# A change to a kernel

A Trainium2 kernel in Tile. Each change is traced through the code before it is run; then its result is given, and at the end why.

## The inputs

From the reference program:

~~~python
kernel_name = 'mk_conv_attn_hybrid_d4_conv_nhwc128_9c205d'
~~~

The reference program's inputs, by name, type and shape:

~~~text
x: float32 [8, 56, 56, 128]
L0_conv_w_in: float32 [128, 128]
L0_conv_b_in: float32 [128]
L0_conv_dw_w: float32 [128, 1, 3, 3]
L0_conv_dw_b: float32 [128]
L0_conv_bn_g: float32 [128]
L0_conv_bn_b: float32 [128]
L0_conv_bn_m: float32 [128]
L0_conv_bn_v: float32 [128]
L0_conv_w_off: float32 [128, 72]
L0_conv_b_off: float32 [72]
L0_conv_w_msk: float32 [128, 36]
L0_conv_b_msk: float32 [36]
L0_conv_w_out: float32 [128, 128]
L0_conv_b_out: float32 [128]
L0_conv_ln1_g: float32 [128]
L0_conv_ln1_b: float32 [128]
L0_conv_w_fc1: float32 [128, 512]
L0_conv_b_fc1: float32 [512]
L0_conv_w_fc2: float32 [512, 128]
L0_conv_b_fc2: float32 [128]
L0_conv_ln2_g: float32 [128]
L0_conv_ln2_b: float32 [128]
L0_conv_gamma1: float32 [128]
L0_conv_gamma2: float32 [128]
L2_attn_W_k: float32 [128, 128]
L2_attn_W_q: float32 [128, 128]
L2_attn_W_v: float32 [128, 128]
L2_attn_W_o: float32 [128, 128]
L2_ffn_gate_w: float32 [64, 128]
L2_ffn_gate_b: float32 [64]
L2_ffn_weight1: float32 [64, 129, 512]
L2_ffn_weight2: float32 [64, 513, 128]
L3_attn_w_in: float32 [384, 128]
L3_attn_w_out: float32 [128, 128]
L3_attn_b_out: float32 [128]
L3_attn_ln_w: float32 [128]
L3_ffn_gate_w: float32 [64, 128]
L3_ffn_gate_b: float32 [64]
L3_ffn_weight1: float32 [64, 129, 512]
L3_ffn_weight2: float32 [64, 513, 128]
~~~

## The kernel

This version passes the check below. Parts that the changes do not touch are left out, as marked.

~~~python
from contextlib import ExitStack
import concourse.bass as bass
import concourse.tile as tile
from concourse import mybir
from concourse._compat import with_exitstack
from concourse.masks import make_identity
F32 = mybir.dt.float32
I32 = mybir.dt.int32
U32 = mybir.dt.uint32
AF = mybir.ActivationFunctionType
ALU = mybir.AluOpType
AX = mybir.AxisListType
PSUM = bass.MemoryType.PSUM
DRAM = bass.MemoryType.DRAM
NB, IH, IW, C = 8, 56, 56, 128
S = IH * IW
T = 112
NT = S // T
GT = 4
NG = NT // GT
QC = GT * T
KT = -(-S // 128)
PW = IW + 2
GRP, NP, CG = 4, 9, 32
GP = GRP * NP
NPOS = (PW - 2) * PW + PW - 1
PT = -(-NPOS // 128)
XPAD = PT * 128 + PW + 2
VW = IW + 4
PH, PX, NX = 7, 4, 14
SW = PX + 4
KP = (PH + 4) * SW
R4 = 4 * C
WB, WCOLS, WSTEP, WITER, WEPS = 64, NB * S * C // 64, 9, 5, 0.01
WHALF = WCOLS // 2
HD, DK = 8, 16
H3, D3 = 4, 32
E, HID, EG = 64, 512, 4
AHEAD = 4
# ... lines 40 to 45 stand in the diff
    pass
def make_consts(tc, pool):
    nc = tc.nc
    k = Consts()
    k.ident = pool.tile([128, 128], F32, name="ident")
    make_identity(nc, k.ident)
    k.eps = pool.tile([128, 1], F32, name="eps_col")
    nc.vector.memset(k.eps, EPS)
    k.mhalf = pool.tile([128, 32], F32, name="mhalf")
    nc.vector.memset(k.mhalf, -0.5)
    k.ones = pool.tile([1, 128], F32, name="ones_row")
    nc.vector.memset(k.ones, 1.0)
    k.expert = pool.tile([128, E], F32, name="expert")
    nc.vector.tensor_tensor(k.expert, k.ident[:, :E], k.ident[:, E:], ALU.add)
    return k
def row_bc(nc, pool, ap, parts, name):
    t = pool.tile([parts, ap.shape[-1]], F32, name=name)
    nc.sync.dma_start(t, ap.partition_broadcast(parts))
    return t
def col(nc, pool, ap, name):
    n = ap.shape[0] // 128
    t = pool.tile([128, n], F32, name=name)
    with nc.allow_non_contiguous_dma(reason="a small vector over the partitions"):
        nc.sync.dma_start(t, ap.rearrange("(n p) -> p n", p=128))
    return t
def norm_stats(nc, k, pool, x, n, tag):
    st = pool.tile([T, n, 6], F32, tag=tag + "st", name=tag + "st")
    mv = pool.tile([T, n, 2], F32, tag=tag + "mv", name=tag + "mv")
    rs = pool.tile([T, n], F32, tag=tag + "rs", name=tag + "rs")
    for i in range(n):
        nc.vector.bn_stats(st[:, i], x[:, i])
        nc.vector.bn_aggr(mv[:, i], st[:, i])
    nc.scalar.activation(rs, mv[:, :, 1], AF.Sqrt, bias=k.eps[:T])
    nc.vector.reciprocal(rs, rs)
    return mv, rs
def normalize(nc, out, x, mv, rs, i):
    nc.vector.tensor_scalar(
        out, x, mv[:, i, 0:1], rs[:, i : i + 1], ALU.subtract, ALU.mult
    )
def transpose_group(nc, k, ps, tag, dst, src, copy):
    p = ps.tile([128, GT, T], F32, tag=tag, name="p_tr")
    for i in range(GT):
        nc.tensor.transpose(p[:, i, :], src[:, i, :], k.ident[:T, :T])
    copy(dst, p.rearrange("p a b -> p (a b)"))
def conv_layer(tc, k, x, w, z):
    nc = tc.nc
    n_batch = x.shape[0]
    with ExitStack() as ctx:
        cp = ctx.enter_context(tc.tile_pool(name="l0c", bufs=1))
        dp = ctx.enter_context(tc.tile_pool(name="l0d", bufs=1, space=DRAM))
# ... lines 96 to 98 left out
        q.om = dp.tile([n_batch, T, NT, 3 * GP], F32, name="om_d")
        q.strips = dp.tile([n_batch, NX, VW, SW, C], F32, name="strips")
        q.tab = dp.tile([PT * 128 * GRP, 4 * CG], F32, name="tab")
# ... lines 102 to 125 left out
        with ExitStack() as pre:
            ip = pre.enter_context(tc.tile_pool(name="l0i", bufs=1))
            hp = pre.enter_context(tc.tile_pool(name="l0h", bufs=2))
# ... lines 129 to 153 left out
            rows = q.strips.rearrange("n k y s c -> (n k) y (s c)")
# ... lines 155 to 164 left out
            for i in range(2):
                xp = ip.tile([C, PW, PW], F32, name=f"xp{i}")
                nc.gpsimd.memset(xp, 0.0)
                images.append(xp)
            for n in range(n_batch):
# ... lines 170 to 173 left out
                xp = images[n % 2]
# ... lines 175 to 207 left out
                acc = hp.tile([C, IH, IW], F32, name="acc")
# ... lines 209 to 258 left out
        taken = nc.values_load(near[0:1, 0:1], min_val=0, max_val=1)
# ... lines 260 to 275 left out
def advance(gens, n=1):
    for g in list(gens[:n]):
        try:
            next(g)
        except StopIteration:
            gens.remove(g)
def sample_near(tc, k, q, n_batch):
    nc = tc.nc
    with ExitStack() as ctx:
        bp = ctx.enter_context(tc.tile_pool(name="snb", bufs=1))
        op = ctx.enter_context(tc.tile_pool(name="sno", bufs=1))
        xp = ctx.enter_context(tc.tile_pool(name="snx", bufs=3))
        hp = ctx.enter_context(tc.tile_pool(name="snh", bufs=1))
        rp = ctx.enter_context(tc.tile_pool(name="snr", bufs=2))
        wp = ctx.enter_context(tc.tile_pool(name="snw", bufs=2))
# ... lines 291 to 293 left out
        WS = KP * GRP + SW * GRP - (PX - 1) * GRP
# ... lines 295 to 301 left out
        def weights(n):
            nc.gpsimd.memset(windows[:, :, :, : 5 * GRP], 0.0)
            for r0 in range(0, PH, 2):
# ... lines 305 to 328 left out
                for p in range(NP):
                    i, j = p // 3, p % 3
                    pr = rp.tile([T, 2 * PX, 3, 3 * GRP], F32, name="pr")[:, : n_r * PX]
# ... lines 332 to 341 left out
        def turn(t):
            first = t * WS - (t // PX * SW + t % PX) * GRP
# ... lines 344 to 374 left out
        def finish(n, r, xt, zt):
            p = ps.tile([C, QC], F32, tag="m", name="p_y")
            nc.tensor.matmul(
                p,
                q.w_out,
                smp[:, r * GT : (r + 1) * GT].rearrange("p t a -> p (t a)"),
                start=True,
                stop=True,
            )
            yT = wp.tile([C, QC], F32, name="yT")
            nc.scalar.activation(yT, p, AF.Identity, bias=q.b_out)
            yield from mlp(tc, k, q, wp, ps, n, r, yT, xt, zt)
# ... lines 387 to 413 left out
    st = wp.tile([T, GT, 6], F32, name="st")
    mv = wp.tile([T, GT, 2], F32, name="mv")
    rs = wp.tile([T, GT], F32, name="rs")
# ... lines 417 to 477 left out
        bp = ctx.enter_context(tc.tile_pool(name="sab", bufs=1))
        wp = ctx.enter_context(tc.tile_pool(name="saw", bufs=1))
# ... lines 480 to 482 left out
        with tc.tile_pool(name="sac", bufs=1) as tp:
            corner_table(tc, k, q, x, n, tp, ps)
        with tc.tile_pool(name="saa", bufs=1) as tp:
# ... lines 486 to 526 left out
def corner_table(tc, k, q, x, n, bp, ps):
# ... lines 528 to 532 left out
    xp = bp.tile([C, XPAD], F32, name="xp")
# ... lines 534 to 552 left out
    for i in range(PT):
# ... lines 554 to 567 left out
        src = p.rearrange("p c (g d) -> p g c d", g=GRP)
# ... lines 569 to 579 left out
def corners(tc, q, n, bp, idx, wt):
# ... lines 581 to 589 left out
    py = bp.tile([T, 1], F32, name="py")
# ... lines 591 to 619 left out
    at = bp.tile([T, 2, NT, GP], F32, name="at")
# ... lines 621 to 632 left out
    low = bp.tile([T, 2, NT, GP], F32, name="low")
# ... lines 634 to 660 left out
def whiten_layer(tc, k, z, y):
    nc = tc.nc
    n_half = -(-WCOLS // WSTEP) // 2
    first = (0, -WHALF % WSTEP)
# ... lines 665 to 668 left out
    with ExitStack() as ctx:
        bp = ctx.enter_context(tc.tile_pool(name="l1b", bufs=1))
        wp = ctx.enter_context(tc.tile_pool(name="l1w", bufs=3))
# ... lines 672 to 686 left out
        for h in range(2):
            rows = slice(h * WB, (h + 1) * WB)
# ... lines 689 to 730 left out
        sq = bp.tile([WB, WB], F32, name="sq")
# ... lines 732 to 749 left out
        zm = k.ident[:WB, :WB]
        for _ in range(WITER):
# ... lines 752 to 765 left out
        both = bp.tile([2 * WB, 2 * WB], F32, name="both")
        nc.vector.memset(both, 0.0)
        nc.vector.tensor_copy(both[:WB, :WB], dm)
        p = ps2.tile([2 * WB, WB], F32, tag="ns", name="p_low")
        nc.tensor.matmul(p[WB:], k.ident[:WB, :WB], dm, start=True, stop=True)
        nc.vector.tensor_copy(both[WB:, WB:], p[WB:])
        for c in range(0, WHALF, WC):
            nc.vector.tensor_scalar(
                x[:, c : c + WC], x[:, c : c + WC], mean, None, ALU.subtract
            )
            o = wp.tile([2 * WB, WC], F32, name="o")
            for i in range(0, WC, 512):
                p = ps.tile([2 * WB, 512], F32, tag="m", name="p_o")
                nc.tensor.matmul(
                    p, both, x[:, c + i : c + i + 512], start=True, stop=True
# ... lines 781 to 783 left out
                else:
                    nc.scalar.copy(o[:, i : i + 512], p)
            for h in range(2):
                nc.sync.dma_start(
                    yf[:, h * WHALF + c : h * WHALF + c + WC],
                    o[h * WB : (h + 1) * WB],
                )
def load_tokens(nc, dst, src):
    nc.sync.dma_start(dst, src.rearrange("(t p) c -> p t c", p=T))
def norm_and_transpose(nc, k, pool, ps, tag, x, xn, xT):
    mv, rs = norm_stats(nc, k, pool, x, NT, "nt")
    for t in range(NT):
        normalize(nc, xn[:, t], x[:, t], mv, rs, t)
    for g in range(NG):
        transpose_group(
            nc,
            k,
            ps,
            tag,
            xT[:, g * QC : (g + 1) * QC],
            xn[:, g * GT : (g + 1) * GT],
            nc.scalar.copy if g % 2 else nc.vector.tensor_copy,
# ... lines 806 to 812 stand in the diff
        cp = ctx.enter_context(tc.tile_pool(name="akc", bufs=1))
        bp = ctx.enter_context(tc.tile_pool(name="akb", bufs=2))
        ps = ctx.enter_context(tc.tile_pool(name="akp", bufs=6, space=PSUM))
        vas = []
        for i in range(2):
            va = cp.tile([128, 2, KT, 4, 32], F32, name=f"va{i}")
            nc.gpsimd.memset(va, 0.0)
            nc.gpsimd.memset(va[:, :, : KT - 1, :, DK : DK + 1], 1.0)
            nc.gpsimd.memset(va[: S - 128 * (KT - 1), :, KT - 1, :, DK : DK + 1], 1.0)
            vas.append(va)
        tops = cp.tile([128, n_b], F32, name="tops")
        wk = w.wk.rearrange("p h d -> p (h d)")
        for n in range(n_b):
# ... lines 826 to 831 stand in the diff
                nc.vector.bn_stats(st[:, i], t_sb[:, i])
                nc.vector.bn_aggr(mv[:, i], st[:, i])
            rs = rsqrt(nc, k, bp, mv, NT)
            xT = bp.tile([C, S], F32, name="xT")
            for g in range(NG):
                xn = bp.tile([T, GT, C], F32, name="xn")
                for i in range(GT):
                    normalize(nc, xn[:, i], t_sb[:, g * GT + i], mv, rs, g * GT + i)
                transpose_group(
                    nc, k, ps, "m", xT[:, g * QC : (g + 1) * QC], xn, nc.scalar.copy
                )
            kT = bp.tile([128, 2, S], F32, name="kT", bufs=1)
            for g in range(2):
                for c in range(NG):
                    cols = slice(c * QC, (c + 1) * QC)
                    p = ps.tile([128, QC], F32, tag="m", name="p_h")
                    nc.tensor.matmul(
                        p, wk[:, g * 128 : (g + 1) * 128], xT[:, cols], start=True, stop=True
                    )
                    if c % 2:
                        nc.scalar.activation(
                            kT[:, g, cols], p, AF.Identity, bias=w.one16, scale=DK**-0.25
                        )
                    else:
                        nc.vector.tensor_scalar(
                            kT[:, g, cols], p, DK**-0.25, w.one16, ALU.mult, ALU.add
                        )
                nc.sync.dma_start(kT_out[n, g], kT[:, g])
            va = vas[n % 2]
            for t, m in key_tiles():
                p = ps.tile([128, 2, 4, DK], F32, tag="m", name="p_v")
                nc.tensor.matmul(
                    p[:m].rearrange("p g j d -> p (g j d)"),
                    xT[:, t * 128 : t * 128 + m],
# ... lines 866 to 869 left out
                if t % 2:
                    nc.scalar.copy(va[:m, :, t, :, :DK], p[:m])
                else:
                    nc.vector.tensor_copy(va[:m, :, t, :, :DK], p[:m])
            for g in range(2):
                nc.sync.dma_start(va_out[n, g], va[:, g].rearrange("p t j d -> p (t j d)"))
            sq = bp.tile([128, 2 * KT * 4, DK], F32, name="sq", bufs=1)
            v = va.rearrange("p g t j d -> p (g t j) d")[:, :, :DK]
            nc.gpsimd.tensor_tensor(sq, v, v, ALU.mult)
            top = bp.tile([128, 2 * KT * 4], F32, name="top")
            nc.vector.tensor_reduce(top, sq, AX.X, ALU.add)
            nc.vector.tensor_reduce(tops[:, n : n + 1], top, AX.X, ALU.max)
        col = cp.tile([128, 1], F32, name="top_c")
        nc.vector.tensor_reduce(col, tops, AX.X, ALU.max)
        p = ps.tile([1, 128], F32, tag="m", name="p_tc")
        nc.tensor.transpose(p, col, k.ident)
        one = cp.tile([1, 1], F32, name="top_1")
        nc.vector.tensor_reduce(one, p, AX.X, ALU.max)
        p = ps.tile([128, 1], F32, tag="m", name="p_low")
        nc.tensor.matmul(p, k.ones, one, start=True, stop=True)
        nc.vector.tensor_scalar(low, p, -(DK**-0.5), None, ALU.mult)
        nc.vector.tensor_scalar(small, low[:1], -SMALL, None, ALU.is_ge)
        nc.vector.tensor_scalar(low, low, 1.0, None, ALU.subtract)
        nc.vector.tensor_tensor(low, low, w.one16, ALU.mult)
def rsqrt(nc, k, pool, mv, n):
    m = mv.shape[0]
    rs = pool.tile([m, n], F32, name="rs")
# ... lines 897 to 1026 stand in the diff
    nc = tc.nc
    n_b = yv.shape[1]
    with tc.For_i(0, n_b) as n:
        with tc.tile_pool(name="tok1", bufs=1) as tp:
            t = tp.tile([T, NT, C], F32, name="t")
            for h in range(2):
                nc.sync.dma_start(t[h * IW : (h + 1) * IW], yv[h, n])
            with ExitStack() as ctx:
                bp = ctx.enter_context(tc.tile_pool(name="aab", bufs=1))
                wp = ctx.enter_context(tc.tile_pool(name="aaw", bufs=2))
                att = bp.tile([T, NT, C], F32, name="att")
                for g in range(2):
                    attention_any(tc, k, w, kT_in[n, g], va_in[n, g], att, g)
                psm = ctx.enter_context(tc.tile_pool(name="aam", bufs=2, space=PSUM))
                for g in range(NG):
                    tiles = slice(g * GT, (g + 1) * GT)
                    aT = wp.tile([C, QC], F32, name="aT")
                    transpose_group(nc, k, psm, "m", aT, att[:, tiles], nc.scalar.copy)
                    p = psm.tile([T, GT, C], F32, tag="m", name="p_o")
                    for i in range(GT):
                        nc.tensor.matmul(
                            p[:, i], aT[:, i * T : (i + 1) * T], w.wo, start=True, stop=True
                        )
                    nc.vector.tensor_tensor(t[:, tiles], t[:, tiles], p, ALU.add)
            nc.sync.dma_start(t_g[n].rearrange("(t p) c -> p t c", p=T), t)
    with ExitStack() as ctx:
        bp = ctx.enter_context(tc.tile_pool(name="arb", bufs=1))
        wp = ctx.enter_context(tc.tile_pool(name="arw", bufs=2))
        ps = ctx.enter_context(tc.tile_pool(name="arp", bufs=4, space=PSUM))
        for n in range(n_b):
            t = bp.tile([T, NT, C], F32, name="t")
            load_tokens(nc, t, t_g[n])
            nc.sync.dma_start(t_out[n].rearrange("(t p) c -> p t c", p=T), t)
            xT = bp.tile([C, S], F32, name="xT")
            norm_and_transpose(nc, k, wp, ps, "m", t, t, xT)
            pr = bp.tile([E, S], F32, name="pr")
            for c in range(NG):
                cols = slice(c * QC, (c + 1) * QC)
                p = ps.tile([E, QC], F32, tag="m", name="p_g")
                nc.tensor.matmul(p, gate_w, xT[:, cols], start=True, stop=True)
                nc.vector.tensor_scalar(pr[:, cols], p, gate_b, None, ALU.add)
            for _ in choose(nc, k, wp, ps, pr, t_out[n], routes[n], pooled[:, n]):
                pass
def divide(nc, k, wp, psm, av_sb, att, g, c):
    p = psm.tile([T, GT, 4, 32], F32, tag="m", name="p_av")
    for i in range(GT):
        nc.tensor.transpose(
            p[:, i].rearrange("p j d -> p (j d)"),
            av_sb[:, i * T : (i + 1) * T],
            k.ident,
        )
    r = wp.tile([T, GT, 4], F32, name="r")
    nc.vector.reciprocal(r, p[:, :, :, DK])
    nc.vector.tensor_tensor(
        att[:, c * GT : (c + 1) * GT, 64 * g : 64 * g + 64].rearrange(
            "p i (j d) -> p i j d", j=4
        ),
        p[:, :, :, :DK],
        r.unsqueeze(3).to_broadcast([T, GT, 4, DK]),
        ALU.mult,
    )
def attention_any(tc, k, w, kT_in, va_in, att, g):
    nc = tc.nc
    with ExitStack() as ctx:
        bp = ctx.enter_context(tc.tile_pool(name="anb", bufs=1))
        wp = ctx.enter_context(tc.tile_pool(name="anw", bufs=3))
        pss = ctx.enter_context(tc.tile_pool(name="ans", bufs=2, space=PSUM))
        psa = ctx.enter_context(tc.tile_pool(name="ana", bufs=2, space=PSUM))
        psm = ctx.enter_context(tc.tile_pool(name="anm", bufs=2, space=PSUM))
        kT = bp.tile([128, S], F32, name="kT")
        nc.sync.dma_start(kT, kT_in)
        va = bp.tile([128, KT, 4, 32], F32, name="va")
# ... lines 1099 to 1105 left out
        for t in range(NT):
            for j in range(4):
                rows = slice(32 * j, 32 * j + DK)
# ... lines 1109 to 1139 left out
        for c in range(NG):
            av = psa.tile([128, QC], F32, tag="av", name="av")
            for t, m in key_tiles():
                for jj in range(2):
                    s = pss.tile([128, 2, 512], F32, tag="s", name="p_s")
                    for u in range(2):
                        rows = slice(32 * (2 * jj + u), 32 * (2 * jj + u) + 32)
# ... lines 1147 to 1164 left out
            av_sb = wp.tile([128, QC], F32, name="av_sb")
            nc.vector.tensor_copy(av_sb, av)
            divide(nc, k, wp, psm, av_sb, att, g, c)
def choose(nc, k, wp, ps, pr, t_in, route, pooled):
# ... lines 1169 to 1171 left out
    at = wp.tile([E, TOP], U32, name="at")
# ... lines 1173 to 1198 left out
    for _ in range(4):
        yield
    rows = wp.tile([128, NC], I32, name="rows")
# ... lines 1202 to 1205 left out
    for _ in range(4):
        yield
    st = wp.tile([128, NC, 6], F32, name="cst")
    mv = wp.tile([128, NC, 2], F32, name="cmv")
# ... lines 1210 to 1212 left out
    rs = rsqrt(nc, k, wp, mv, NC)
# ... lines 1214 to 1233 left out
class Spread:
    def __init__(self, tc, pool, n_b):
# ... lines 1236 to 1238 left out
        self.rows = pool.tile([128, n_b, NC], I32, name="s_r")
    def prepare(self, tc, n, wp, route, t_in, first):
# ... lines 1241 to 1247 left out
        rows = wp.tile([128, NC], I32, name="rows")
# ... lines 1249 to 1259 left out
                out = wp.tile([128, TOP * E], F32, name="same")
# ... lines 1261 to 1267 left out
    def run(self, tc, oe_in, dest):
        nc = tc.nc
        n_b = oe_in.shape[0]
# ... lines 1271 to 1273 left out
        with tc.tile_pool(name="spp", bufs=4, space=PSUM) as ps:
            for n in range(n_b):
                p = ps.tile([128, NC, C], F32, name="p_s")
# ... lines 1277 to 1295 left out
class Experts:
# ... lines 1297 to 1317 left out
    def run(self, k, pooled, out):
        tc = self.tc
        nc = tc.nc
        n_b = pooled.shape[1]
        with ExitStack() as ctx:
            cp = ctx.enter_context(tc.tile_pool(name="exc", bufs=1))
# ... lines 1324 to 1331 left out
            for q in range(n_q):
                w1, w2 = loaded[q]
                p = ps.tile([128, HID], F32, tag="h", name="p_h")
                rows = [p[32 * j : 32 * j + 32] for j in range(EG)]
# ... lines 1336 to 1383 left out
def context_sums(tc, k, w, t_in, xT_out, tot, den):
    nc = tc.nc
    n_b = len(t_in)
    with ExitStack() as ctx:
        cp = ctx.enter_context(tc.tile_pool(name="csc", bufs=1))
        bp = ctx.enter_context(tc.tile_pool(name="csb", bufs=3))
        wp = ctx.enter_context(tc.tile_pool(name="csw", bufs=3))
# ... lines 1391 to 1393 left out
        def group(n, g):
# ... lines 1395 to 1400 left out
            rs, mv = group_stats(nc, k, wp, t)
            yield
            ms = minus_mean(nc, wp, rs, mv)
            xn = wp.tile([T, GT, C], F32, name="xn", bufs=6)
            scale_shift(nc, xn, t, rs, ms)
            yield
            xT = wp.tile([C, QC], F32, name="xT")
# ... lines 1408 to 1441 left out
def group_stats(nc, k, pool, x):
    st = pool.tile([T, GT, 6], F32, name="st")
    mv = pool.tile([T, GT, 2], F32, name="mv")
# ... lines 1445 to 1457 left out
def context_weights(tc, k, w, pool, tot, den):
    nc = tc.nc
    cw = pool.tile([C, C], F32, name="cw")
    with ExitStack() as ctx:
        bp = ctx.enter_context(tc.tile_pool(name="cwb", bufs=1))
# ... lines 1463 to 1465 left out
        sums = bp.tile([C, C], F32, name="sums")
# ... lines 1467 to 1492 left out
def query_bound(tc, k, w, w_in, low, small):
    nc = tc.nc
    with ExitStack() as ctx:
        bp = ctx.enter_context(tc.tile_pool(name="qbb", bufs=1))
# ... lines 1497 to 1499 left out
        sq = bp.tile([C, C], F32, name="sq")
# ... lines 1501 to 1515 left out
def linear_layer(tc, k, w, low, cw, t_in, xT_in, t_out, out, gate_w, gate_b, routes, pooled):
    nc = tc.nc
    n_b = pooled.shape[1]
    G = GT * H3
    with ExitStack() as ctx:
        bp = ctx.enter_context(tc.tile_pool(name="llb", bufs=2))
        wp = ctx.enter_context(tc.tile_pool(name="llw", bufs=3))
        ps = ctx.enter_context(tc.tile_pool(name="llp", bufs=8, space=PSUM))
        st_of = {}
        def group(n, g):
            if g == 0:
                t = bp.tile([T, NT, C], F32, name="t")
                load_tokens(nc, t, t_in[n])
                pr = bp.tile([E, S], F32, name="pr")
                st_of[n] = t, pr
            t, pr = st_of[n]
            t = t[:, g * GT : (g + 1) * GT]
            xT = wp.tile([C, QC], F32, name="xT")
# ... lines 1534 to 1565 left out
            sq = wp.tile([T, GT], F32, name="sq")
# ... lines 1567 to 1570 left out
            rs = wp.tile([T, GT], F32, name="rs")
            nc.vector.tensor_scalar(rs, sq, 1.0 / C, EPS, ALU.mult, ALU.add)
            nc.gpsimd.tensor_tensor(rs, rs, k.mhalf[:T, :GT], ALU.pow)
            yield
            for i in range(GT):
                nc.vector.scalar_tensor_tensor(
                    y[:, i], p[:, i], rs[:, i : i + 1], w.ln_w, ALU.mult, ALU.mult
# ... lines 1578 to 1580 left out
            rs, mv = group_stats(nc, k, wp, t)
            yield
            ms = minus_mean(nc, wp, rs, mv)
            xn = wp.tile([T, GT, C], F32, name="xn")
            scale_shift(nc, xn, t, rs, ms)
            if g == NG - 1:
                for d in (t_out[n], out[n]):
# ... lines 1588 to 1590 left out
            transpose_group(nc, k, ps, "m", nT, xn, nc.scalar.copy)
            yield
            p = ps.tile([E, QC], F32, tag="m", name="p_g")
            nc.tensor.matmul(p, gate_w, nT, start=True, stop=True)
            nc.scalar.activation(
                pr[:, g * QC : (g + 1) * QC], p, AF.Identity, bias=gate_b
            )
            if g == NG - 1:
                yield from choose(nc, k, wp, ps, pr, t_out[n], routes[n], pooled[:, n])
        pipeline([group(n, g) for n in range(n_b) for g in range(NG)], 1)
def transposed(nc, k, pool, ps, ap, name):
    m = ap.shape[0] // 128
# ... lines 1603 to 1605 left out
    for i in range(m):
        p = ps.tile([128, 128], F32, tag="tr", name="p_tr")
        nc.tensor.transpose(p, raw[:, i], k.ident)
        nc.vector.tensor_copy(t[:, i * 128 : (i + 1) * 128], p)
    return t
def gate_weights(nc, k, pool, ps, gate_w, gate_b, name):
    raw = pool.tile([E, C], F32, name=name + "_raw")
    nc.sync.dma_start(raw, gate_w)
    p = ps.tile([C, E], F32, tag="tr", name="p_tr")
    nc.tensor.transpose(p, raw, k.ident[:E, :E])
    t = pool.tile([C, E], F32, name=name)
    nc.vector.tensor_copy(t, p)
    b = pool.tile([E, 1], F32, name=name + "_b")
    with nc.allow_non_contiguous_dma(reason="one bias on each partition"):
        nc.sync.dma_start(b, gate_b.unsqueeze(1))
    return t, b
def token_layers(tc, k, a, y, out):
    nc = tc.nc
    n_b = out.shape[0]
    with ExitStack() as ctx:
        cp = ctx.enter_context(tc.tile_pool(name="tlc", bufs=1))
        dp = ctx.enter_context(tc.tile_pool(name="tld", bufs=1, space=DRAM))
# ... lines 1628 to 1633 stand in the diff
        routes = [
            [dp.tile([2, TOP, E], F32, name=f"route{i}_{n}") for n in range(n_b)]
            for i in range(2)
        ]
        oe_d = [dp.tile([n_b, E, C], F32, name=f"oe_d{i}") for i in range(2)]
        w = Consts()
        with tc.tile_pool(name="tlp", bufs=2, space=PSUM) as ps:
            wkT = transposed(nc, k, cp, ps, a["L2_attn_W_k"], "wkT")
            w.wk = cp.tile([C, HD, 32], F32, name="wk")
            nc.vector.memset(w.wk, 0.0)
            nc.vector.tensor_copy(
                w.wk[:, :, :DK], wkT.rearrange("p (h d) -> p h d", h=HD)
            )
            w.wv = wkT
            w.wo = transposed(nc, k, cp, ps, a["L2_attn_W_o"], "wo")
            w.w_in = transposed(nc, k, cp, ps, a["L3_attn_w_in"], "w_in")
            w.w_out = transposed(nc, k, cp, ps, a["L3_attn_w_out"], "w_out")
            gates = [
                gate_weights(
                    nc, k, cp, ps, a[f"L{i}_ffn_gate_w"], a[f"L{i}_ffn_gate_b"], f"gate{i}"
                )
                for i in (2, 3)
            ]
        w.b_out = row_bc(nc, cp, a["L3_attn_b_out"], C, "b_out")
        w.ln_w = row_bc(nc, cp, a["L3_attn_ln_w"], T, "ln_w")
        w.one16 = cp.tile([128, 1], F32, name="one16")
        nc.vector.tensor_reduce(w.one16, k.ident[:, DK::32], AX.X, ALU.add)
# ... lines 1661 to 1679 stand in the diff
        den = mp.tile([C, 1], F32, name="den")
        context_sums(tc, k, w, t_a, xT_d, tot, den)
        with tc.tile_pool(name="ex3", bufs=AHEAD) as xp:
            ex = Experts(tc, xp, a["L3_ffn_weight1"], a["L3_ffn_weight2"], AHEAD)
            cw = context_weights(tc, k, w, mp, tot, den)
            dest = (cw, t_a, xT_d, t_c, out, *gates[1], routes[1], pooled[1])
            taken = nc.values_load(small3[0:1, 0:1], min_val=0, max_val=1)
            with tc.If(taken > 0) as both:
                linear_layer(tc, k, w, low3, *dest)
            with both.Else():
                linear_layer(tc, k, w, None, *dest)
            flat = out.rearrange("n s c -> (n s) c")
            firsts = [n * S for n in range(n_b)]
            run_experts(
                tc, k, ex, pooled[1], oe_d[1], routes[1], t_c, firsts, [flat] * n_b
            )
def run_experts(tc, k, ex, pooled, oe, routes, t_in, firsts, dests):
    with ExitStack() as ctx:
        sp = ctx.enter_context(tc.tile_pool(name="rxs", bufs=1))
        wp = ctx.enter_context(tc.tile_pool(name="rxw", bufs=3))
        spread = Spread(tc, sp, len(t_in))
        todo = [
            spread.prepare(tc, n, wp, routes[n], t_in[n], firsts[n])
            for n in range(len(t_in))
        ]
        for _ in ex.run(k, pooled, oe):
            advance(todo, 2)
        while todo:
            advance(todo, 2)
        spread.run(tc, oe, lambda n: dests[n][:, :])
@with_exitstack
def conv_attn_hybrid_kernel(ctx, tc, a, out):
    cp = ctx.enter_context(tc.tile_pool(name="const", bufs=1))
    dp = ctx.enter_context(tc.tile_pool(name="between", bufs=1, space=DRAM))
    n_b = a["x"].shape[0]
    k = make_consts(tc, cp)
    z = dp.tile([IH, n_b, IW, C], F32, name="z")
    y = dp.tile([IH, n_b, IW, C], F32, name="y")
# ... lines 1718 to 1726 left out
_FFN = ["gate_w", "gate_b", "weight1", "weight2"]
# ... lines 1728 to 1735 left out
_OUT = ((NB, IH, IW, C), "float32")
def kernel(**inputs):
# ... lines 1738 to 1748 left out
    shape, dtype = _OUT
# ... lines 1750 to 1756 left out
~~~

## The check

Each version is built for the chip and then run in the instruction-level simulator with its race detector on. The run must end, and the outputs must be finite and agree with the reference within bounds. A version can fail by a data race, a semaphore race, a deadlock, NaN or inf, wrong values, a read of memory that it has not written, or a refusal by the build. The simulator fills memory that was never written with NaN and refuses most reads of bytes that still belong to an earlier tile. Tile gives a tile its slot at its first write; tiles of one tag take their slots in the order in which the code first writes them, while other ready work may be reordered; a deadlock over slots is found when the kernel is built.

## Change 1, to the kernel above

~~~diff
--- before.py
+++ after.py
@@ -40,6 +40,9 @@
 EPS = 1e-5
 TOP = 8
 NC = TOP * E // 128
+QB, NQ = 384, 8
+KB = QB // 128
+LAG = 6
 SMALL = 60.0
 SMALL3 = 40.0
 class Consts:
@@ -806,7 +809,7 @@
         )
 def key_tiles():
     return [(t, min(128, S - 128 * t)) for t in range(KT)]
-def attention_keys(tc, k, w, yv, kT_out, va_out, low, small):
+def attention_keys(tc, k, w, yv, tok, kT_out, va_out, low, small):
     nc = tc.nc
     n_b = yv.shape[1]
     with ExitStack() as ctx:
@@ -826,6 +829,7 @@
             t_sb = bp.tile([T, NT, C], F32, name="t")
             for h in range(2):
                 nc.sync.dma_start(t_sb[h * IW : (h + 1) * IW], yv[h, n])
+            nc.sync.dma_start(tok[n].rearrange("(t p) c -> p t c", p=T), t_sb)
             mv = bp.tile([T, NT, 2], F32, name="mv")
             st = bp.tile([T, NT, 6], F32, name="st")
             for i in range(NT):
@@ -897,130 +901,285 @@
     nc.vector.tensor_scalar(rs, mv[:, :, 1], EPS, None, ALU.add)
     nc.gpsimd.tensor_tensor(rs, rs, k.mhalf[:m, :n], ALU.pow)
     return rs
-def attend(tc, k, w, low, yv, kT_in, va_in, t_out, gate_w, gate_b, routes, pooled):
+def query_blocks():
+    tiles = key_tiles()
+    ends = [KB * b for b in range(NQ)] + [KT]
+    return [
+        (128 * a, min(128 * b, S) - 128 * a, tiles[a:b]) for a, b in zip(ends, ends[1:])
+    ]
+def attend(tc, k, w, low, tok, kT_in, va_in, t_out, gate_w, gate_b, routes, pooled):
     nc = tc.nc
-    n_b = yv.shape[1]
+    n_b = len(tok)
+    blocks = query_blocks()
+    last = NQ - 1
     with ExitStack() as ctx:
-        kp = ctx.enter_context(tc.tile_pool(name="atk", bufs=2))
+        kp = ctx.enter_context(tc.tile_pool(name="atk", bufs=1))
         bp = ctx.enter_context(tc.tile_pool(name="atb", bufs=1))
-        wp = ctx.enter_context(tc.tile_pool(name="atw", bufs=2))
-        ep = ctx.enter_context(tc.tile_pool(name="ate", bufs=3))
-        psm = ctx.enter_context(tc.tile_pool(name="atm", bufs=3, space=PSUM))
-        pss = ctx.enter_context(tc.tile_pool(name="ats", bufs=2, space=PSUM))
+        wp = ctx.enter_context(tc.tile_pool(name="atw", bufs=1))
+        ep = ctx.enter_context(tc.tile_pool(name="ate", bufs=2))
+        tp = ctx.enter_context(tc.tile_pool(name="att", bufs=2))
+        xp = ctx.enter_context(tc.tile_pool(name="atx", bufs=3))
+        pss = ctx.enter_context(tc.tile_pool(name="ats", bufs=5, space=PSUM))
         psa = ctx.enter_context(tc.tile_pool(name="ata", bufs=1, space=PSUM))
-        ctx.enter_context(tc.manual_schedule(engines={nc.tensor.engine}))
+        psx = ctx.enter_context(tc.tile_pool(name="atp", bufs=1, space=PSUM))
+        psm = ctx.enter_context(tc.tile_pool(name="atm", bufs=1, space=PSUM))
+        ctx.enter_context(
+            tc.manual_schedule(
+                engines={
+                    e.engine for e in (nc.tensor, nc.scalar, nc.vector, nc.gpsimd, nc.sync)
+                }
+            )
+        )
         parts = [(n, g) for n in range(n_b) for g in range(2)]
-        steps = [(n, g, c, t, m) for n, g in parts for c in range(NG) for t, m in key_tiles()]
-        keys, queries, exps, later = {}, {}, {}, []
-        att = bp.tile([T, NT, C], F32, name="att")
+        steps = []
+        for u in range(len(parts)):
+            for b in reversed(range(NQ)):
+                for a in reversed(range(b + 1)):
+                    for i, (_, m) in enumerate(blocks[a][2]):
+                        steps.append((u, b, a, i, m))
+                if b != last:
+                    steps.append((u, b, last, KB, S - 128 * (KT - 1)))
+        keys, queries, exps, squares, sums = {}, {}, {}, {}, {}
+        jobs, adds, later = [], [], []
+        att = bp.tile([128, KT, C], F32, name="att")
         pr = bp.tile([E, S], F32, name="pr")
-        def load_keys(n, g):
-            kT = kp.tile([128, S], F32, name="kT")
-            nc.sync.dma_start(kT, kT_in[n, g])
-            va = kp.tile([128, KT, 4, 32], F32, name="va")
-            nc.sync.dma_start(va.rearrange("p t j d -> p (t j d)"), va_in[n, g])
-            keys[n, g] = kT, va
-        def make_queries(n, g, c):
-            q = wp.tile([128, QC], F32, name="q", bufs=3)
-            nc.vector.tensor_scalar(
-                q, keys[n, g][0][:, c * QC : (c + 1) * QC], low, None, ALU.add
+        acc = [bp.tile([128, w_], F32, name=f"acc{b}") for b, (_, w_, _) in enumerate(blocks)]
+        done = [0] * NQ
+        def load_keys(u, b):
+            first, width, tiles = blocks[b]
+            n, g = parts[u]
+            kT = kp.tile([128, width], F32, name=f"kT{b}")
+            nc.sync.dma_start(kT, kT_in[n, g, :, first : first + width])
+            va = kp.tile([128, len(tiles), 4, 32], F32, name=f"va{b}")
+            nc.sync.dma_start(
+                va.rearrange("p t j d -> p (t j d)"),
+                va_in[n, g, :, first : first + 128 * len(tiles)],
             )
-            queries[n, g, c] = q
-        def scores(n, g, c, t, m):
-            kT, q = keys[n, g][0], queries[n, g, c]
-            ss = [psm.tile([128, QC], F32, tag="m", name="p_s") for _ in range(2)]
-            s2 = pss.tile([128, 2, 512], F32, name="p_s2")
-            ss += [s2[:, 0, :QC], s2[:, 1, :QC]]
+            keys[u, b] = kT, va
+        def by_square(a):
+            return a[:, :QB].rearrange("p (k s i) -> p s k i", s=4, i=32)
+        def in_order(a):
+            return a[:, :QB].rearrange("p (s k i) -> p s k i", s=4, i=32)
+        def make_queries(u, b):
+            kT, width = keys[u, b][0], blocks[b][1]
+            q = wp.tile([128, QB + 64], F32, name="q", bufs=2)
+            nc.vector.tensor_scalar(in_order(q), by_square(kT), low, None, ALU.add)
+            if width > QB:
+                nc.vector.tensor_scalar(q[:, QB:width], kT[:, QB:], low, None, ALU.add)
+            queries[u, b] = q
+        def scores(u, b, a, i, m):
+            kT, q, width = keys[u, a][0], queries[u, b], blocks[b][1]
+            e = ep.tile([128, 4, QB + 64], F32, name="e")
+            ss = [pss.tile([128, 512], F32, tag="s", name="p_s") for _ in range(4)]
             for j in range(4):
                 rows = slice(32 * j, 32 * j + 32)
                 nc.tensor.matmul(
-                    ss[j][:m],
-                    kT[rows, t * 128 : t * 128 + m],
-                    q[rows],
+                    ss[j][:m, :width],
+                    kT[rows, 128 * i : 128 * i + m],
+                    q[rows, :width],
                     start=True,
                     stop=True,
                 )
-            e = ep.tile([128, 4, QC], F32, name="e")
-            for j in range(2):
-                nc.scalar.activation(e[:m, j], ss[j][:m], AF.Exp)
-            nc.scalar.activation(e[:m, 2:], s2[:m, :, :QC], AF.Exp)
-            exps[n, g, c, t] = e
-        def finish(n, g, c, av_sb):
-            tiles = slice(c * GT, (c + 1) * GT)
-            divide(nc, k, wp, psm, av_sb, att, g, c)
+            for j in range(4):
+                nc.scalar.activation(e[:m, j, :width], ss[j][:m, :width], AF.Exp)
+            exps[u, b, a, i] = e
+        def transpose_squares(u, b, a, i):
+            if i == 0:
+                squares[u, b, a] = tp.tile([128, 4, KB, 4, KB * 32], F32, name="sq")
+            sq = squares[u, b, a]
+            for j in (0, 2):
+                nc.vector.transpose(
+                    sq[:, :, i, j : j + 2].rearrange("p s j c -> p j s c"),
+                    exps[u, b, a, i][:, j : j + 2, :QB].rearrange(
+                        "p j (s c) -> p j s c", s=4
+                    ),
+                )
+        def move_squares(u, b, a):
+            sq = squares.pop((u, b, a)).rearrange("p s a j c -> p s (a j c)")
+            x = xp.tile([128, 4, KB * 4 * KB * 32], F32, name="x")
+            for r in range(4):
+                for src in (0, 2, 1, 3):
+                    dst = (src + r) % 4
+                    nc.sync.dma_start(
+                        x[32 * dst : 32 * dst + 32, src], sq[32 * src : 32 * src + 32, dst]
+                    )
+            jobs.append([u, b, a, x.rearrange("p s (a f) -> p (s a) f", a=KB), 0])
+        def weigh(av, u, b, i, m, e, start, stop):
+            for j in range(4):
+                out = av[32 * j : 32 * j + 32]
+                if len(e[j].shape) == 3:
+                    out = out.rearrange("p (a i) -> p a i", i=32)
+                nc.tensor.matmul(out, keys[u, b][1][:m, i, j, :], e[j], start=start, stop=stop)
+        def from_squares():
+            u, b, a, x, i = jobs[0]
+            if i == 0:
+                sums[0] = psx.tile([128, QB], F32, tag="x", name="avx")
+            e = [x[:, :, (KB * j + i) * 32 : (KB * j + i) * 32 + 32] for j in range(4)]
+            weigh(sums[0], u, b, i, 128, e, i == 0, i == KB - 1)
+            jobs[0][4] += 1
+            if i == KB - 1:
+                jobs.pop(0)
+                take(u, a, sums[0])
+        def take(u, b, av):
+            width = blocks[b][1]
+            to = acc[b]
+            if done[b]:
+                to = wp.tile([128, QB], F32, name="more", bufs=2)
+                nc.scalar.copy(to, av[:, :QB])
+                adds.append((b, to))
+            else:
+                nc.scalar.copy(by_square(to), in_order(av))
+                if width > QB:
+                    nc.scalar.copy(to[:, QB:], av[:, QB:width])
+            done[b] += 1
+            if done[b] == NQ - b:
+                adds.append((b, u))
+        def add():
+            while adds:
+                b, more = adds.pop(0)
+                if isinstance(more, int):
+                    later.append(finish(*parts[more], b))
+                else:
+                    to = by_square(acc[b])
+                    nc.vector.tensor_tensor(to, to, in_order(more), ALU.add)
+        def finish(n, g, b):
+            first, width, tiles = blocks[b]
+            spans = [(128, slice(0, KB), slice(first, first + QB))]
+            if width > QB:
+                spans.append((64, slice(KB, KB + 1), slice(first + QB, first + width)))
+            here = att[:, KB * b : KB * b + len(tiles)]
+            p = psm.tile([128, KB + 1, 4, 32], F32, tag="m", name="p_av")
+            for i, (_, m) in enumerate(tiles):
+                nc.tensor.transpose(
+                    p[:m, i].rearrange("p j d -> p (j d)"),
+                    acc[b][:, 128 * i : 128 * i + m],
+                    k.ident,
+                )
+            done[b] = 0
+            r = wp.tile([128, KB + 1, 4], F32, name="r", bufs=2)
+            for m, i, _ in spans:
+                nc.vector.reciprocal(r[:m, i], p[:m, i, :, DK])
+                nc.vector.tensor_tensor(
+                    here[:m, i, 64 * g : 64 * g + 64].rearrange("p i (j d) -> p i j d", j=4),
+                    p[:m, i, :, :DK],
+                    r[:m, i].unsqueeze(3).to_broadcast([m, i.stop - i.start, 4, DK]),
+                    ALU.mult,
+                )
             yield
             if g == 0:
                 return
-            t_sb = wp.tile([T, GT, C], F32, name="t")
-            for h in range(2):
-                nc.sync.dma_start(t_sb[h * IW : (h + 1) * IW], yv[h, n, :, tiles, :])
-            aT = wp.tile([C, QC], F32, name="aT")
-            transpose_group(nc, k, psm, "m", aT, att[:, tiles], nc.vector.tensor_copy)
-            yield
-            p = psm.tile([T, GT, C], F32, tag="m", name="p_o")
-            for i in range(GT):
+            t_sb = wp.tile([128, KB + 1, C], F32, name="t", bufs=2)
+            for m, i, s in spans:
+                nc.sync.dma_start(
+                    t_sb[:m, i], tok[n][s].rearrange("(t p) c -> p t c", p=m)
+                )
+            aT = wp.tile([C, QB + 64], F32, name="aT")
+            p = psm.tile([C, 512], F32, tag="m", name="p_tr")
+            for i, (_, m) in enumerate(tiles):
+                nc.tensor.transpose(
+                    p[:, 128 * i : 128 * i + m], here[:m, i], k.ident[:m, :m]
+                )
+            nc.vector.tensor_copy(aT[:, :width], p[:, :width])
+            yield
+            p = psm.tile([128, KB + 1, C], F32, tag="m", name="p_o")
+            for i, (_, m) in enumerate(tiles):
                 nc.tensor.matmul(
-                    p[:, i], aT[:, i * T : (i + 1) * T], w.wo, start=True, stop=True
-                )
-            nc.vector.tensor_tensor(t_sb, t_sb, p, ALU.add)
-            nc.sync.dma_start(
-                t_out[n].rearrange("(t p) c -> p t c", p=T)[:, tiles], t_sb
+                    p[:m, i], aT[:, 128 * i : 128 * i + m], w.wo, start=True, stop=True
+                )
+            st = wp.tile([128, KB + 1, 6], F32, name="st")
+            mv = wp.tile([128, KB + 1, 2], F32, name="mv")
+            rs = wp.tile([128, KB + 1], F32, name="rs")
+            for m, i, s in spans:
+                nc.vector.tensor_tensor(t_sb[:m, i], t_sb[:m, i], p[:m, i], ALU.add)
+                nc.sync.dma_start(
+                    t_out[n][s].rearrange("(t p) c -> p t c", p=m), t_sb[:m, i]
+                )
+                for c in range(i.start, i.stop):
+                    nc.vector.bn_stats(st[:m, c], t_sb[:m, c])
+                    nc.vector.bn_aggr(mv[:m, c], st[:m, c])
+                nc.vector.tensor_scalar(rs[:m, i], mv[:m, i, 1], EPS, None, ALU.add)
+                nc.gpsimd.tensor_tensor(
+                    rs[:m, i], rs[:m, i], k.mhalf[:m, : i.stop - i.start], ALU.pow
+                )
+            yield
+            xn = wp.tile([128, KB + 1, C], F32, name="xn")
+            for i, (_, m) in enumerate(tiles):
+                nc.vector.tensor_scalar(
+                    xn[:m, i],
+                    t_sb[:m, i],
+                    mv[:m, i, 0:1],
+                    rs[:m, i : i + 1],
+                    ALU.subtract,
+                    ALU.mult,
+                )
+            yield
+            xT = wp.tile([C, QB + 64], F32, name="xT")
+            p = psm.tile([C, 512], F32, tag="m", name="p_tr")
+            for i, (_, m) in enumerate(tiles):
+                nc.tensor.transpose(p[:, 128 * i : 128 * i + m], xn[:m, i], k.ident[:m, :m])
+            nc.vector.tensor_copy(xT[:, :width], p[:, :width])
+            yield
+            p = psm.tile([E, 512], F32, tag="m", name="p_g")
+            nc.tensor.matmul(p[:, :width], gate_w, xT[:, :width], start=True, stop=True)
+            nc.vector.tensor_scalar(
+                pr[:, first : first + width], p[:, :width], gate_b, None, ALU.add
             )
-            st = wp.tile([T, GT, 6], F32, name="st")
-            mv = wp.tile([T, GT, 2], F32, name="mv")
-            for i in range(GT):
-                nc.vector.bn_stats(st[:, i], t_sb[:, i])
-                nc.vector.bn_aggr(mv[:, i], st[:, i])
-            rs = rsqrt(nc, k, wp, mv, GT)
-            yield
-            xn = wp.tile([T, GT, C], F32, name="xn")
-            for i in range(GT):
-                normalize(nc, xn[:, i], t_sb[:, i], mv, rs, i)
-            yield
-            xT = wp.tile([C, QC], F32, name="xT")
-            transpose_group(nc, k, psm, "m", xT, xn, nc.vector.tensor_copy)
-            yield
-            p = psm.tile([E, QC], F32, tag="m", name="p_g")
-            nc.tensor.matmul(p, gate_w, xT, start=True, stop=True)
-            nc.vector.tensor_scalar(
-                pr[:, c * QC : (c + 1) * QC], p, gate_b, None, ALU.add
-            )
-            yield
-            if c == NG - 1:
+            yield
+            ready.append(n)
+            if ready.count(n) == NQ:
                 yield from choose(nc, k, wp, psm, pr, t_out[n], routes[n], pooled[:, n])
-        load_keys(*parts[0])
-        make_queries(0, 0, 0)
+        ready = []
+        loads = [(u, b) for u in range(1, len(parts)) for b in reversed(range(NQ))]
+        def reload(i):
+            while loads:
+                u, b = loads[0]
+                if (u - 1, b) not in used or any(j[:2] == [u - 1, b] for j in jobs):
+                    return
+                load_keys(*loads.pop(0))
+        used = set()
+        for b in reversed(range(NQ)):
+            load_keys(0, b)
+        make_queries(0, last)
         scores(*steps[0])
         av = None
-        for i, (n, g, c, t, m) in enumerate(steps):
-            if c == 0 and t == 0:
-                u = parts.index((n, g)) + 1
-                if u < len(parts):
-                    load_keys(*parts[u])
-            if t == KT // 2:
-                u = i + KT
-                if u < len(steps):
-                    make_queries(*steps[u][:3])
+        for i, (u, b, a, c, m) in enumerate(steps):
             if i + 1 < len(steps):
                 scores(*steps[i + 1])
-            if t == 0:
+            if a < b:
+                transpose_squares(u, b, a, c)
+            add()
+            if i % 2:
                 advance(later)
-                av = psa.tile([128, QC], F32, tag="av", name="av")
-            e = exps.pop((n, g, c, t))
-            for j in range(4):
-                nc.tensor.matmul(
-                    av[32 * j : 32 * j + 32, :],
-                    keys[n, g][1][:m, t, j, :],
-                    e[:m, j, :],
-                    start=(t == 0),
-                    stop=(t == KT - 1),
-                )
-            if t == KT - 1:
-                av_sb = wp.tile([128, QC], F32, name="av_sb")
-                nc.vector.tensor_copy(av_sb, av)
-                later.append(finish(n, g, c, av_sb))
-            elif t % 2:
-                advance(later)
+            if i + 3 < len(steps) and steps[i + 3][:2] != steps[i + 2][:2]:
+                make_queries(*steps[i + 3][:2])
+            opens = i == 0 or steps[i - 1][:2] != (u, b)
+            closes = i + 1 == len(steps) or steps[i + 1][:2] != (u, b)
+            if opens:
+                av = psa.tile([128, 512], F32, tag="av", name="av")
+            e = exps.pop((u, b, a, c))
+            width = blocks[b][1]
+            weigh(
+                av[:, :width],
+                u,
+                a,
+                c,
+                m,
+                [e[:m, j, :width] for j in range(4)],
+                opens,
+                closes,
+            )
+            if a < b and c == KB - 1:
+                move_squares(u, b, a)
+            if closes:
+                take(u, b, av)
+                used.add((u, b))
+            waiting = sum(KB - j[4] for j in jobs)
+            if waiting > LAG or (jobs and i + 1 == len(steps)):
+                from_squares()
+            reload(i)
+        while jobs:
+            from_squares()
+        add()
         while later:
             advance(later)
 def attend_any(tc, k, w, yv, kT_in, va_in, t_out, gate_w, gate_b, routes, pooled, t_g):
@@ -1628,6 +1787,7 @@
         t_a = [dp.tile([S, C], F32, name=f"t_a{n}") for n in range(n_b)]
         t_c = [dp.tile([S, C], F32, name=f"t_c{n}") for n in range(n_b)]
         t_g = dp.tile([n_b, S, C], F32, name="t_g")
+        tok = [dp.tile([S, C], F32, name=f"tok{n}") for n in range(n_b)]
         kT_d = dp.tile([n_b, 2, 128, S], F32, name="kT_d")
         va_d = dp.tile([n_b, 2, 128, KT * 128], F32, name="va_d")
         xT_d = dp.tile([n_b, C, S], F32, name="xT_d")
@@ -1661,19 +1821,19 @@
         yv = y.rearrange("(t a) n w c -> a n w t c", a=2)
         low = cp.tile([128, 1], F32, name="low")
         small = cp.tile([1, 1], I32, name="small")
-        attention_keys(tc, k, w, yv, kT_d, va_d, low, small)
+        attention_keys(tc, k, w, yv, tok, kT_d, va_d, low, small)
         pooled = [cp.tile([C, n_b, E], F32, name=f"pooled{i}") for i in range(2)]
         low3 = cp.tile([128, 1], F32, name="low3")
         small3 = cp.tile([1, 1], I32, name="small3")
         query_bound(tc, k, w, a["L3_attn_w_in"], low3, small3)
-        with tc.tile_pool(name="ex2", bufs=AHEAD - 1) as xp:
-            ex = Experts(tc, xp, a["L2_ffn_weight1"], a["L2_ffn_weight2"], AHEAD - 1)
-            dest = (t_a, *gates[0], routes[0], pooled[0])
-            taken = nc.values_load(small[0:1, 0:1], min_val=0, max_val=1)
-            with tc.If(taken > 0) as both:
-                attend(tc, k, w, low, yv, kT_d, va_d, *dest)
-            with both.Else():
-                attend_any(tc, k, w, yv, kT_d, va_d, *dest, t_g)
+        dest = (t_a, *gates[0], routes[0], pooled[0])
+        taken = nc.values_load(small[0:1, 0:1], min_val=0, max_val=1)
+        with tc.If(taken > 0) as both:
+            attend(tc, k, w, low, tok, kT_d, va_d, *dest)
+        with both.Else():
+            attend_any(tc, k, w, yv, kT_d, va_d, *dest, t_g)
+        with tc.tile_pool(name="ex2", bufs=AHEAD) as xp:
+            ex = Experts(tc, xp, a["L2_ffn_weight1"], a["L2_ffn_weight2"], AHEAD)
             run_experts(tc, k, ex, pooled[0], oe_d[0], routes[0], t_a, [0] * n_b, t_a)
         mp = ctx.enter_context(tc.tile_pool(name="tlm", bufs=1))
         tot = mp.tile([C, C], F32, name="tot")
~~~

### Trace

1. The diff in order.
 - Constants: QB=384, NQ=8, KB=3, LAG=6.
 - `attention_keys`: gains `tok` and one store of `t_sb` into `tok[n]`.
 - `query_blocks`: splits 25 key tiles into 8 blocks.
 - `attend` pools: `atk` goes from 2 bufs to 1; PSUM is `ats` 5, `ata` 1, `atp` 1, `atm` 1; the manual schedule now covers tensor, scalar, vector, gpsimd and sync.
 - `attend` body: steps list, per-block tiles `kT{b}`, `va{b}`, `acc{b}`, reordered queries, transposed squares `sq`, moved squares `x`, `take`/`add`/`finish`, and `reload`.
 - `token_layers`: `tok` DRAM tiles; the `ex2` pool opens after attention with AHEAD bufs.

2. Is every `tok[n]` byte written before `finish` reads it? `t_sb` is filled for all 112 partitions by two loads, then stored with `"(t p) c -> p t c"`, covering all 3136 tokens. `finish` reads `tok[n][s]` in spans of 384 and, for block 7, 64 rows. Tile tracks that DRAM dependency. Closed.

3. Block shapes. `ends` = 0, 3, ..., 21, 25. Blocks 0 to 6 hold 3 tiles and 384 columns. Block 7 starts at 2688, with 3136-2688 = 448 columns and tiles of 128, 128, 128, 64. PSUM banks: 5+1+1+1 = 8, each tile at most 512 fp32 per partition. That fits exactly.

4. Are squares placed correctly? `q` column s*96+k*32+i is token k*128+s*32+i. After the 32x32 block transpose, `sq[32*src+i, s, tile, j, k*32+y]` holds the score of key 32*src+y against that query. The DMA puts slice `dst` of block `src` into `x[32*dst.., src]`, so the partition of `x` becomes dst*32+i, the row of tile k. `x[:, :, (KB*j+i)*32 : ...]` is [128, 12, 32] with 12=(s a); strides 1152 and 384 merge because 3*384=1152. Output column s*96+a*32+y matches `in_order`. The values agree. Only a<b is transposed, so a is at most 6 and m is 128.

5. SBUF size. Keys 12544+12800, `att` 12800, `pr` 12544, `acc` 12544 give 63232 bytes. Printed `wp` tiles add about 16.6 KB, `e` 14336, `sq` 36864, `x` 55296: near 186 KB in bytes, against about 212992. The tiles of `choose`, `cp` and `make_consts` share the remaining 26 KB or so; not all of those lines are printed, so the total cannot be formed. Nothing printed breaks it.

6. Does `done[b]` get reset before the next part reaches `acc[b]`? Each part has 25+91 = 116 steps. For an odd part, a finish takes 7 advances, 14 steps; that of block 0 starts about step 140 after the part's start, while the next part's square (7,0) reaches `take` about step 148. The margin is narrow but the reset comes first. `advance(later)` drives only the first generator, so the single `psm` bank is used by one generator at a time.

7. Key reload. `loads` begins with (1,7), then (1,6), and so on. The guard is `if (u - 1, b) not in used or any(j[:2] == [u - 1, b] for j in jobs): return`. For block 7 of part 0, `used.add((0, 7))` comes at step 24, the closing step of b=7 (7*3+4 = 25 steps).
 Jobs [0,7,a] are pushed at steps 6, 9, ..., 24. With LAG 6 the first is processed at steps 12 to 14, then one every three steps. After step 26 the jobs (7,1) and (7,0) remain. Step 30 pushes (6,5), so (7,1) runs at 30 to 32; step 33 pushes (6,4), so (7,0) runs at 33 to 35. At the end of step 35 `reload` therefore calls `load_keys(1, 7)`.

8. Is anything of part 0 still to read `kT7` or `va7` then? The step list has `if b != last: steps.append((u, b, last, KB, S - 128 * (KT - 1)))`. Hence (0,6,7,3) is step 25+21 = 46, and further ones follow for b=5 down to 0, the last being step 115. Each calls `scores`, which takes `kT = keys[u, a][0]` with a=7, and `weigh`, which takes `keys[u, a][1]`. The dictionary key is (0,7), so these read the old tiles, after the code has asked for the new ones. The guard tests use of block 7 as queries and as squares, but not as the 64-row remainder for the other blocks.

9. Could two slots absorb that? `kp = ... tile_pool(name="atk", bufs=1)`, and the tag `kT7` has one slot. The DMA in `load_keys(1, 7)` is the first write of the new `kT7`. It needs the old tile's release, which depends on all its accessors, step 115's matmuls included.

10. Does the wait close into a cycle? Sync is in the manual schedule, so its DMAs issue in code order. The load stands on sync at the end of iteration 35. The moves of square (6,3) come at iteration 36 (steps 34 to 36 are a=3), behind it on sync. PE order is manual too: jobs (6,5) run at 36 to 38, (6,4) at 39 to 41, (6,3) from 42. The (6,3) matmuls need `x`, whose DMAs are stuck behind the load. The matmuls of `scores(*steps[46])` are issued at iteration 45, after them on PE. So load waits for step 46 and later matmuls, those wait in PE order for `from_squares` at iteration 42, and that waits for sync, held by the load. The cycle does not depend on timing.

11. Other blocks: block 6 is read as keys only for b=7 and 6, so its reload after (0,6) closes is sound. The fault is block 7's alone. Moving `ex2` adds no reader before its writer.

12. Forecast: the certain fault is the early reload of block 7 into a one-slot tag while six later blocks, and the seventh of step 46, still read the old tile; with sync and PE held in code order it forms a cycle over slots, which the build finds. No earlier failure is seen in the printed lines; the space total, partly unprinted, is the main alternative.

Verdict before the run: it deadlocks (chance of passing: 5 in 100).

### Result

The version deadlocked.

~~~text
DeadlockException: Deadlock detected!
Tile kT7_21833 (needed by I-21834, InstDMACopy from kernel.py::952) is waiting for a slot of tag 'kT7' (without tag= or offset=, a tile's tag is its name) of pool 'atk' (bufs=1); all of that tag's slots are held by kT7_20838.
Tile sq_21982 (needed by I-21983, InstStreamTranspose from kernel.py::991) is waiting for a slot of tag 'sq' (without tag= or offset=, a tile's tag is its name) of pool 'att' (bufs=2); all of that tag's slots are held by sq_21798, sq_21891.
Tile e_21993 (needed by I-22002, InstActivation from kernel.py::984) is waiting for a slot of tag 'e' (without tag= or offset=, a tile's tag is its name) of pool 'ate' (bufs=2); all of that tag's slots are held by e_21927, e_21969.
Tile p_s_22020 (needed by I-22024, InstMatmult from kernel.py::976) is waiting for a slot of tag 's' of pool 'ats' (bufs=5); all of that tag's slots are held by p_s_21994, p_s_21995, p_s_21996, p_s_21997, p_s_22019.
If the tiles on a line above must be live at the same time, raise bufs= for their tag or give some of them another tag.
  line 1913, in kernel: with tile.TileContext(nc) as tc:
~~~

## Trying a fix

Steps 7 to 10 found this: `kT7_21833` waits on line 1 for the slot of `kT7_20838`, pool `atk`, bufs=1. The message's remaining lines name `sq`, `e` and `s`. Only block 7's 64-row remainder outlives the reload guard, so it needs its own two-slot tiles.

~~~diff
--- before.py
+++ after.py
@@ -947,14 +947,18 @@
         done = [0] * NQ
         def load_keys(u, b):
-            first, width, tiles = blocks[b]
+            first, width, _ = blocks[b]
             n, g = parts[u]
-            kT = kp.tile([128, width], F32, name=f"kT{b}")
-            nc.sync.dma_start(kT, kT_in[n, g, :, first : first + width])
-            va = kp.tile([128, len(tiles), 4, 32], F32, name=f"va{b}")
-            nc.sync.dma_start(
-                va.rearrange("p t j d -> p (t j d)"),
-                va_in[n, g, :, first : first + 128 * len(tiles)],
-            )
-            keys[u, b] = kT, va
+            pieces = [(b, first, QB, KB, 1)]
+            if width > QB:
+                pieces.append((NQ, first + QB, width - QB, 1, 2))
+            for at, lo, cols, count, bufs in pieces:
+                kT = kp.tile([128, cols], F32, name=f"kT{at}", bufs=bufs)
+                nc.sync.dma_start(kT, kT_in[n, g, :, lo : lo + cols])
+                va = kp.tile([128, count, 4, 32], F32, name=f"va{at}", bufs=bufs)
+                nc.sync.dma_start(
+                    va.rearrange("p t j d -> p (t j d)"),
+                    va_in[n, g, :, lo : lo + 128 * count],
+                )
+                keys[u, at] = kT, va
         def by_square(a):
             return a[:, :QB].rearrange("p (k s i) -> p s k i", s=4, i=32)
@@ -966,8 +970,11 @@
             nc.vector.tensor_scalar(in_order(q), by_square(kT), low, None, ALU.add)
             if width > QB:
-                nc.vector.tensor_scalar(q[:, QB:width], kT[:, QB:], low, None, ALU.add)
+                nc.vector.tensor_scalar(
+                    q[:, QB:width], keys[u, NQ][0], low, None, ALU.add
+                )
             queries[u, b] = q
         def scores(u, b, a, i, m):
-            kT, q, width = keys[u, a][0], queries[u, b], blocks[b][1]
+            kb, ki = (NQ, 0) if i == KB else (a, i)
+            kT, q, width = keys[u, kb][0], queries[u, b], blocks[b][1]
             e = ep.tile([128, 4, QB + 64], F32, name="e")
             ss = [pss.tile([128, 512], F32, tag="s", name="p_s") for _ in range(4)]
@@ -976,5 +983,5 @@
                 nc.tensor.matmul(
                     ss[j][:m, :width],
-                    kT[rows, 128 * i : 128 * i + m],
+                    kT[rows, 128 * ki : 128 * ki + m],
                     q[rows, :width],
                     start=True,
@@ -1006,4 +1013,6 @@
             jobs.append([u, b, a, x.rearrange("p s (a f) -> p (s a) f", a=KB), 0])
         def weigh(av, u, b, i, m, e, start, stop):
+            if i == KB:
+                b, i = NQ, 0
             for j in range(4):
                 out = av[32 * j : 32 * j + 32]
~~~

`kT7` and `va7` now hold three full tiles, whose last reads are traced before step 35's reload. The remainder has two slots, so part 1's load takes the free one and part 2's waits only for part 0's finished steps. It adds 768 bytes per partition, likely within the space left. Later risks are the single `psm` slot inside the left-out lines of `choose` and the unprinted space total. Chance of passing: 77 in 100.

The patched version passed the check.

The pass confirms that the remainder's own two-slot tiles remove the cycle, and that the space total and `choose`, over whose left-out lines the forecast guessed, let the build through; the patched version was not run on a chip. It cures the fault and adds no order. It gives up 768 bytes per partition, net, and one more pair of loads for each part. The printed lines show no other block that needs the same mend.

## Why change 1 failed

A tile's slot is free only after all its accessors, which is Tile's rule, so, where work that the old tile's later readers depend on stands behind the load on a queue kept in code order, a guard for a reload into one slot has to cover those readers too. Before the change `kT` and `va` had `bufs=2`, the next part's load came at the first step of a part, when the part before had been traced in full, and only the tensor engine was in the manual schedule.

On a chip. The build stops while the instructions are being ordered, so no program exists and nothing reaches a chip.

The trace in hindsight. Steps 7 to 10 decided it, and their recounted numbers hold: the reload at step 35, the reads from step 46 on, one slot, and sync order. The message shows a nearer link than step 10's matmuls at iteration 42: the slots of `sq`, `e` and `p_s` run out first, and the tensor queue stops at the scores for step 43, issued earlier in iteration 42. Step 10's own cycle also holds.

Step 6 is off in "about step 148": `take` of (7,0) comes at 116 + 35 = 151, against a reset at about 139, so its conclusion stands. Step 5 left the space total open; the patched version, which adds 768 bytes per partition, builds, so space is settled.

To carry over. When a reload into a one-slot tag is guarded by a list of finished uses, list every later step that looks up the old tile by its key, and check what stands behind the waiting DMA on a queue kept in code order.
